# A change to a kernel

A Trainium2 kernel in raw Bass for eight cores. Each change is traced through the code before it is run; then its result is given, and at the end why.

## The inputs

From the reference program:

~~~python
kernel_name = 'mk_seq_postln_d1_jaxref_1024_e2a92d'
~~~

The reference program's inputs, by name, type and shape, before any split over the cores:

~~~text
L0_attn_x: float32 [1, 16384, 1024]
L0_attn_time_mix_k: float32 [1, 1, 1024]
L0_attn_time_mix_v: float32 [1, 1, 1024]
L0_attn_time_mix_r: float32 [1, 1, 1024]
L0_attn_time_decay: float32 [16, 64]
L0_attn_time_first: float32 [16, 64]
L0_attn_Wk: float32 [1024, 1024]
L0_attn_Wv: float32 [1024, 1024]
L0_attn_Wr: float32 [1024, 1024]
L0_attn_Wo: float32 [1024, 1024]
L0_attn_ln_g: float32 [1024]
L0_attn_ln_b: float32 [1024]
L0_ffn_gate_w: float32 [8, 1024]
L0_ffn_w_up: float32 [8, 2048, 1024]
L0_ffn_w_down: float32 [8, 1024, 2048]
L0_ffn_expert_bias: float32 [8]
~~~

## The kernel

This version passes the check below. Parts that the changes do not touch are left out, as marked.

~~~python
import contextlib
import numpy as np
import concourse.bass as bass
import concourse.mybir as mybir
from concourse.bass_utils import run_bass_kernel_spmd
F32 = mybir.dt.float32
BF16 = mybir.dt.bfloat16
I32 = mybir.dt.int32
U8 = mybir.dt.uint8
AF = mybir.ActivationFunctionType
ALU = mybir.AluOpType
AX = mybir.AxisListType
NCORES = 8
C = 1024
KC = 8
TC = 2048
WARM = 512
TT = 512
NT = 1 + TC // TT
NE = 8
HID = 2048
HC = HID // 128
LN_EPS = 1e-5
NEG = -1e30
NSUB = TC // 128
QE = 8192
NSLOT = 8
RING = 8
NRE = 4
NYB = 8
NPAIR = 23
SPLIT = 12
NBLK = 2 * NPAIR
ORDER = [u for i in range(SPLIT) for u in (i, NPAIR - 1 - i)][:NPAIR]
assert sorted(ORDER) == list(range(NPAIR))
FIRST = [2 * _n for _n in range(NPAIR + 1)]
NLIST = NPAIR
CST = {}
_n = 0
for _name, _w in (("tmk", 8), ("tmv", 8), ("tmr", 8), ("td", 8), ("tf", 8), ("g", 8), ("b", 8),
                  ("gate", 64), ("ident", 128), ("eb", 32), ("pri", 32), ("ebase", 32),
                  ("p", 1), ("sub", 16), ("iota", 128), ("k256", 64), ("lt", 72), ("eq", 8), ("j", 1), ("j1", 1),
                  ("iota1", NBLK), ("erow", 128), ("wrow", 16), ("e2k", 8)):
    CST[_name] = (_n, _n + _w)
    _n += _w
CSTW = _n
class Signal:
    def __init__(self, sem, known):
        self.sem = sem
        self.known = known
        self.found = {}
        self.n = 0
    def up(self, *event, step=1):
        self.n += step
        self.found[event] = self.n
        return self.sem, step
    def at(self, *event):
        return self.known[event] if self.known is not None else 1
def view(t, first, *dims, partitions=128):
    return bass.AP(t, first, [[t.shape[1], partitions], *[list(d) for d in dims]])
SIGNALS = ("p_k", "p_v", "p_r", "p_stat", "p_wo", "p_round", "p_logit", "p_rank", "p_setup", "p_count", "p_tok",
           "p_up", "p_dn", "p_xt",
           "a_dec", "a_k", "a_osq", "a_cvec", "a_setup", "a_sq", "a_root", "a_x1b", "a_x1", "a_gt", "a_score",
           "a_relu", "a_xt", "a_ss", "a_sd", "a_out",
           "v_tm", "v_mixk", "v_mixv", "v_mixr", "v_kv", "v_scan", "v_state", "v_wkv", "v_o",
           "v_gb", "v_wo", "v_st", "v_z", "v_ln", "v_mask", "v_pre", "v_dst", "v_hot", "v_tok", "v_tab", "v_fin", "v_h", "v_yb",
           "v_z1", "v_z2", "v_nm", "v_set",
           "g_d", "g_x")
LOADS = ("d_cst", "d_cstb", "d_wk", "d_wv", "d_wr", "d_wo", "d_x", "d_x1",
         "d_xr0", "d_xr1", "d_xr2", "d_xr3", "d_x1in", "d_out", "d_y")
def build_once(known):
    nc = bass.Bass("TRN2", target_bir_lowering=False)
    xt_d = nc.dram_tensor("xt", [NT, 128, KC * (TT + 1)], F32, kind="ExternalInput").ap()
    xr_d = nc.dram_tensor("xr", [TC, C], F32, kind="ExternalInput").ap()
    wk_d = nc.dram_tensor("wk", [128, KC * C], F32, kind="ExternalInput").ap()
    wv_d = nc.dram_tensor("wv", [128, KC * C], F32, kind="ExternalInput").ap()
    wr_d = nc.dram_tensor("wr", [128, KC * C], F32, kind="ExternalInput").ap()
    wo_d = nc.dram_tensor("wo", [128, KC * C], F32, kind="ExternalInput").ap()
    wx_d = nc.dram_tensor("wx", [NE * 16 * 128, QE // 4], F32, kind="ExternalInput").ap()
    cst_d = nc.dram_tensor("cst", [128, CSTW], F32, kind="ExternalInput").ap()
    cstb_d = nc.dram_tensor("cstb", [128, 384], F32, kind="ExternalInput").ap()
    out_d = nc.dram_tensor("out", [TC, C], F32, kind="ExternalOutput").ap()
    x1_d = nc.dram_tensor("x1", [TC, C], BF16, kind="Internal").ap()
    y_d = nc.dram_tensor("y", [NBLK * 128, C], BF16, kind="Internal").ap()
    st = contextlib.ExitStack()
    with st:
        def sb(name, shape, dt):
            return st.enter_context(nc.sbuf_tensor(name, shape, dt))
        W8 = sb("W8", [128, NSLOT * QE * 2], U8)
        XTN = KC * (TT + 1)
        F8 = sb("F8", [128, 4 * XTN + 6 * 8192 + 4096], U8)
        CONST = sb("CONST", [128, CSTW], F32)
        CONSTB = sb("CONSTB", [128, 384], BF16)
        DEC = sb("DEC", [128, KC], F32)
        STATE = sb("STATE", [128, KC], F32)
        SMALL = sb("SMALL", [128, 96], F32)
        MASK1 = sb("MASK1", [128, NSUB * NE], BF16)
        MASK2 = sb("MASK2", [128, NSUB * NE], BF16)
        PRE = sb("PRE", [128, 32], BF16)
        CUM = sb("CUM", [128, NE], BF16)
        BOTH = sb("BOTH", [128, 32], BF16)
        D1 = sb("D1", [128, NSUB], F32)
        D2 = sb("D2", [128, NSUB], F32)
        LOI = sb("LOI", [128, 16], I32)
        HILO = sb("HILO", [128, 16], F32)
        TOKS = sb("TOKS", [128, 256], F32)
        HIGH = sb("HIGH", [128, 8 * 128], BF16)
        PI1 = sb("PI1", [128, NSUB], I32)
        PI2 = sb("PI2", [128, NSUB], I32)
        WW1 = sb("WW1", [128, NSUB], F32)
        WW2 = sb("WW2", [128, NSUB], F32)
        RT = sb("RT", [128, 320], F32)
        EX = sb("EX", [128, 112], F32)
        TOK = sb("TOK", [128, 128], F32)
        ONEHOT = sb("ONEHOT", [128, NBLK], F32)
        IDX = sb("IDX", [128, NBLK], I32)
        GROUP = sb("GROUP", [128, 2 * NPAIR], F32)
        LASTS = sb("LASTS", [128, 6 * NSUB], F32)
        def c(name, a=0, b=None):
            lo, hi = CST[name]
            return CONST[:, lo + a:(hi if b is None else lo + b)]
        TRI = CONSTB[:, 0:128]
        ONEB = CONSTB[:, 128:256]
        IDB = CONSTB[:, 256:384]
        IDF = c("ident")
        SL = 2 * QE
        SLOT = [W8[:, i * SL:(i + 1) * SL].bitcast(BF16) for i in range(NSLOT)]
        WKT, WVT, WRT, WOT = [w.rearrange("p (k m) -> p k m", k=KC) for w in SLOT[0:4]]
        O = W8[:, 4 * SL:4 * SL + 8192].bitcast(BF16).rearrange("p (k t) -> p k t", k=KC)
        OSQ = W8[:, 4 * SL + 8192:5 * SL].bitcast(BF16).rearrange("p (k t) -> p k t", k=KC)
        GB = W8[:, 3 * SL + 8192:3 * SL + 12288].bitcast(F32).rearrange("p (k m) -> p k m", k=KC)
        SUMS = W8[:, 3 * SL + 12288:4 * SL].bitcast(F32)
        PICKG, PICKB, ONES = [W8[:, 3 * SL + 6144 + 512 * i:3 * SL + 6656 + 512 * i].bitcast(F32) for i in range(3)]
        ZX = W8[:, 5 * SL:6 * SL].bitcast(F32).rearrange("p (j c) -> p j c", j=4)
        X1B = W8[:, 6 * SL:6 * SL + 8192].bitcast(BF16).rearrange("p (n c) -> p n c", n=4)
        GT = W8[:, 6 * SL + 8192:6 * SL + 12288].bitcast(F32).rearrange("p (k t) -> p k t", k=KC)
        LOW = W8[:, 6 * SL + 12288:7 * SL].bitcast(BF16).rearrange("p (n r) -> p n r", n=8)
        WOS = W8[:, 5 * SL:7 * SL].bitcast(F32).rearrange("p (k m) -> p k m", k=KC)
        KB, KV, A, D = [[W8[:, 7 * SL + 4096 * n + 2048 * i:7 * SL + 4096 * n + 2048 * (i + 1)].bitcast(F32)
                         for i in range(2)] for n in range(4)]
        XT = F8[:, 0:4 * XTN].bitcast(F32).rearrange("p (k t) -> p k t", k=KC)
        MK, MV, MR = [[F8[:, 4 * XTN + (2 * i + b) * 8192:4 * XTN + (2 * i + b + 1) * 8192].bitcast(BF16)
                       .rearrange("p (k t) -> p k t", k=KC) for b in range(2)] for i in range(3)]
        CV = F8[:, 4 * XTN + 49152:4 * XTN + 53248].bitcast(F32)
        MEANW = CV
        XG = F8[:, 0:16384].bitcast(BF16).rearrange("p (n c) -> p n c", n=RING)
        XTT = [F8[:, 16384 + 4096 * i:20480 + 4096 * i].bitcast(BF16).rearrange("p (k t) -> p k t", k=KC)
               for i in range(2)]
        HT = [F8[:, 24576 + 8192 * i:32768 + 8192 * i].bitcast(BF16).rearrange("p (k t) -> p k t", k=HC)
              for i in range(2)]
        RE = [F8[:, 40960 + 1024 * i:41984 + 1024 * i].bitcast(BF16) for i in range(NRE)]
        YB = [F8[:, 45056 + 2048 * i:47104 + 2048 * i].bitcast(BF16) for i in range(NYB)]
        WIDX = F8[:, 61440:61440 + 64 * NPAIR].bitcast(I32)
        JUNK = F8[:, 40960:45056].bitcast(BF16)
        YA = W8[:, 4 * SL:8 * SL].bitcast(BF16).rearrange("p (n c) -> p n c", n=2 * NSUB)
        X1L = [F8[:, o:o + 2048].bitcast(BF16) for o in [2048 * i for i in range(12)] + [32768 + 2048 * i for i in range(4)]]
        OUT = W8[:, 0:4 * SL].bitcast(F32).rearrange("p (n c) -> p n c", n=NSUB)
        U = [st.enter_context(nc.psum_tensor(f"U{i}", [128, 1024], F32)) for i in range(4)]
        P = [U[i // 2][:, (i % 2) * 512:(i % 2) * 512 + 512] for i in range(8)]
        PB = [p.bitcast(BF16) for p in P]
        sg = {s: Signal(st.enter_context(nc.semaphore(s)), known and known[s]) for s in SIGNALS}
        sem = {s: st.enter_context(nc.semaphore(s)) for s in LOADS}
        wsem = [st.enter_context(nc.semaphore(f"w{i}")) for i in range(NSLOT)]
        gsem = [st.enter_context(nc.semaphore(f"rows{s}")) for s in range(RING)]
        ysem = [st.enter_context(nc.semaphore(f"y{i}")) for i in range(NYB)]
        tsem = [st.enter_context(nc.semaphore(f"ya{i}")) for i in range(NSUB)]
        xrsem = [sem["d_xr0"], sem["d_xr1"], sem["d_xr2"], sem["d_xr3"]]
        def up(name, *event):
            return sg[name].up(*event)
        def at(name, *event):
            return sg[name].sem, sg[name].at(*event)
        def down_bank(n, half, b):
            return 5 + (4 * n + 2 * half + b) % 3
        V, S, T_, G, SY = nc.vector, nc.scalar, nc.tensor, nc.gpsimd, nc.sync
        blk = st.enter_context(nc.Block())
        LAST = NT - 1
        @blk.tensor
        def _(eng):
            def project(bank, w, x, mc):
                for kc in range(KC):
                    ins = T_.matmul(P[bank], w[:, kc, mc * 128:(mc + 1) * 128], x[:, kc, :],
                                    start=(kc == 0), stop=(kc == KC - 1))
                return ins
            def gate_round(t, m, bank):
                j, half = divmod(m, 2)
                eng.wait_ge(*at("a_x1", t, j))
                for i in range(4):
                    k = half * 4 + i
                    ins = T_.transpose(P[bank][:, i * 128:(i + 1) * 128],
                                       ZX[:, j, k * 128:(k + 1) * 128], IDF)
                ins.then_inc(*up("p_round", t, m))
            def logits(t, j):
                eng.wait_ge(*at("a_gt", t, 2 * j + 1))
                if t > 1 and j == 0:
                    eng.wait_ge(*at("a_score", t - 1))
                    eng.wait_ge(*at("v_dst", t - 1, "d"))
                for k in range(KC):
                    ins = T_.matmul(P[7][:, j * 8:(j + 1) * 8], GT[:, k, :],
                                    c("gate", k * 8, k * 8 + 8),
                                    start=(k == 0), stop=(k == KC - 1))
                ins.then_inc(*up("p_logit", t, j))
            def rank(t):
                eng.wait_ge(*at("v_pre", t))
                eng.wait_ge(*at("a_score", t))
                T_.matmul(P[7][:, 64:96], TRI, BOTH[:, :], start=True, stop=False)
                T_.matmul(P[7][:, 64:96], ONEB, PRE[:, :], start=False, stop=True
                          ).then_inc(*up("p_rank", t))
            def tokens(t):
                eng.wait_ge(*at("v_hot", t, "s"))
                for i in range(8):
                    ins = T_.matmul(P[1][:, 0:256], HIGH[:, i * 128:(i + 1) * 128], LOW[:, i, :],
                                    start=(i == 0), stop=(i == 7))
                ins.then_inc(*up("p_tok", t))
            def fold(mc):
                if mc == 0:
                    eng.wait_ge(sem["d_wo"], 16)
                    eng.wait_ge(*at("v_gb"))
                if mc < 4:
                    for kc in (2 * mc, 2 * mc + 1):
                        for n in range(2):
                            ins = T_.matmul(P[6 + n], GB[:, kc, :], WOS[:, kc, n * 512:(n + 1) * 512],
                                            start=(kc == 0), stop=(kc == KC - 1))
                    if mc == 3:
                        ins.then_inc(*up("p_setup", "sums"))
                elif mc in (5, 6):
                    eng.wait_ge(*at("a_setup", "sums" if mc == 5 else "mean"))
                    for n in range(2):
                        ins = T_.matmul(P[6 + n], PICKG if mc == 5 else PICKB, SUMS[:, n * 512:(n + 1) * 512],
                                        start=True, stop=True)
                    ins.then_inc(*up("p_setup", "g" if mc == 5 else "b"))
            def attention(t):
                b = t % 2
                for mc in range(KC):
                    if mc == 0:
                        eng.wait_ge(sem["d_wk"], 16)
                        eng.wait_ge(*at("v_mixk", t, KC - 1))
                    if t > 3 and mc == 1:
                        eng.wait_ge(*at("v_tok", t - 3))
                    if mc >= 2:
                        eng.wait_ge(*at("a_k", t, mc - 2))
                    elif t > 0:
                        eng.wait_ge(*at("a_k", t - 1, KC - 2 + mc))
                    if t > 1 and mc == 0:
                        eng.wait_ge(*at("v_st", t - 1, "mean"))
                    project(mc % 2, WKT, MK[b], mc).then_inc(*up("p_k", t, mc))
                    if mc == 0:
                        eng.wait_ge(sem["d_wv"], 16)
                        eng.wait_ge(*at("v_mixv", t, KC - 1))
                    if mc >= 2:
                        eng.wait_ge(*at("v_kv", t, mc - 2))
                    elif t > 0:
                        eng.wait_ge(*at("v_kv", t - 1, KC - 2 + mc))
                    if t > 1 and mc == 0:
                        eng.wait_ge(*at("v_z", t - 1, 2))
                    project(2 + mc % 2, WVT, MV[b], mc).then_inc(*up("p_v", t, mc))
                    if t > 0:
                        if mc == 0:
                            eng.wait_ge(sem["d_wr"], 16)
                            eng.wait_ge(*at("v_mixr", t, KC - 1))
                        if mc >= 2:
                            eng.wait_ge(*at("v_o", t, mc - 2))
                        if t > 1 and mc == 0:
                            eng.wait_ge(*at("v_z", t - 1, 3))
                        project(4 + mc % 2, WRT, MR[b], mc).then_inc(*up("p_r", t, mc))
                    if t == 1:
                        fold(mc)
                    if t > 1:
                        if mc > 0:
                            eng.wait_ge(*at("a_gt", t - 1, mc - 1))
                        if mc in (2, 4, 6):
                            logits(t - 1, mc // 2 - 1)
                        gate_round(t - 1, mc, 6)
                    if t > 2 and mc == 1:
                        rank(t - 2)
            def stats(t):
                eng.wait_ge(*at("v_o", t, KC - 1))
                eng.wait_ge(*at("a_osq", t, KC - 1))
                if t == 1:
                    eng.wait_ge(sem["d_cstb"], 16)
                for j in range(4):
                    for i, src in enumerate((O, OSQ)):
                        for kc in range(KC):
                            ins = T_.matmul(P[0][:, 2 * j + i:2 * j + i + 1],
                                            src[:, kc, j * 128:(j + 1) * 128], ONEB[:, 0:1],
                                            start=(kc == 0), stop=(kc == KC - 1))
                ins.then_inc(*up("p_stat", t))
            def out_proj(t):
                if t == 1:
                    eng.wait_ge(*at("v_wo", KC - 1))
                for j in range(4):
                    if j >= 2:
                        eng.wait_ge(*at("v_z", t, j - 2))
                    for n in range(2):
                        for kc in range(KC):
                            ins = T_.matmul(P[2 + 2 * (j % 2) + n], O[:, kc, j * 128:(j + 1) * 128],
                                            WOT[:, kc, n * 512:(n + 1) * 512],
                                            start=(kc == 0), stop=(kc == KC - 1))
                    ins.then_inc(*up("p_wo", t, j))
            attention(0)
            for t in range(1, NT):
                attention(t)
                if t > 1:
                    logits(t - 1, 3)
                stats(t)
                if t > 2:
                    tokens(t - 2)
                out_proj(t)
            rank(LAST - 1)
            for m in range(8):
                bank = (0, 2, 6)[m % 3]
                if m >= 3:
                    eng.wait_ge(*at("a_gt", LAST, m - 3))
                elif bank == 2:
                    eng.wait_ge(*at("v_z", LAST, 2))
                elif bank == 0:
                    eng.wait_ge(*at("v_st", LAST, "mean"))
                gate_round(LAST, m, bank)
                if m in (3, 5, 7):
                    logits(LAST, m // 2 - 1)
# ... lines 320 to 332 left out
            def rows_t(blk):
                eng.wait_ge(gsem[blk % RING], 16 * (blk // RING + 1))
                if blk >= 1:
                    eng.wait_ge(*at("a_xt", blk - 1))
                for k in range(KC):
                    ins = T_.transpose(PB[4][:, k * 128:(k + 1) * 128],
                                       XG[:, blk % RING, k * 128:(k + 1) * 128], IDB)
                ins.then_inc(*up("p_xt", blk))
            def weights(n, quarter):
                q = 4 * (n % 2) + quarter
                eng.wait_ge(wsem[q], 16 + 64 * (n // 2))
                return SLOT[q]
            def up_half(n, half):
# ... lines 346 to 348 left out
                for j in range(4 * half, 4 * half + 4):
                    if j >= 4:
                        eng.wait_ge(*at("a_relu", n, j - 4))
                    elif n > 0:
                        eng.wait_ge(*at("a_relu", n - 1, HC // 2 - 4 + j))
                    for hb in (2 * j, 2 * j + 1):
# ... lines 355 to 359 left out
            def down_half(n, half):
                w = weights(n, 2 + half).rearrange("p (k m) -> p k m", k=HC)
                for b in range(2):
                    if 4 * n + 2 * half + b >= 3:
                        eng.wait_ge(*at("v_yb", 4 * n + 2 * half + b - 3))
                    for k in range(HC):
                        ins = T_.matmul(P[down_bank(n, half, b)], HT[n % 2][:, k, b * 128:(b + 1) * 128],
                                        w[:, k, :], start=(k == 0), stop=(k == HC - 1))
                    ins.then_inc(*up("p_dn", n, b, half))
# ... lines 369 to 383 left out
        def _(eng):
            def mix(t, kc, name, dst, tm):
                if kc == 0 and t >= 2:
                    eng.wait_ge(*at({"v_mixk": "p_k", "v_mixv": "p_v", "v_mixr": "p_r"}[name], t - 2, KC - 1)) \
                        if not (name == "v_mixr" and t == 2) else None
                eng.wait_ge(*at("g_d", t, kc))
                V.scalar_tensor_tensor(dst[t % 2][:, kc, :], D[kc % 2], c(tm, kc, kc + 1),
                                       XT[:, kc, 0:TT], ALU.mult, ALU.add
                                       ).then_inc(*up(name, t, kc))
            def mixes(t, kc, which):
                if "k" in which:
                    mix(t, kc, "v_mixk", MK, "tmk")
                if "v" in which:
                    mix(t, kc, "v_mixv", MV, "tmv")
                if "r" in which and t > 0:
                    mix(t, kc, "v_mixr", MR, "tmr")
            def chain(t, mc):
# ... lines 401 to 410 left out
                V.tensor_tensor_scan(A[i], view(DEC, mc, [0, TT]), KV[i],
                                     STATE[:, mc:mc + 1] if t > 0 else 0.0, ALU.mult, ALU.add
                                     ).then_inc(*up("v_scan", t, mc))
                if nxt:
# ... lines 415 to 423 left out
                if t > 0:
                    if t > 1 and mc == 0:
                        eng.wait_ge(*at("p_wo", t - 1, 3))
                    eng.wait_ge(*at("v_wkv", t, mc))
# ... lines 428 to 430 left out
            def fold():
                eng.wait_ge(*at("a_setup", "mean"))
                eng.wait_ge(*at("p_setup", "b"))
                for kc in range(KC):
                    V.scalar_tensor_tensor(WOT[:, kc, :], WOS[:, kc, :], c("g", kc, kc + 1), MEANW,
                                           ALU.mult, ALU.subtract).then_inc(*up("v_wo", kc))
# ... lines 437 to 450 left out
            def zed(t, j):
                eng.wait_ge(*at("p_wo", t, j))
                eng.wait_ge(*at("g_x", t, j))
                V.scalar_tensor_tensor(ZX[:, j, :], U[1 + j % 2][:, :], RSTD0[:, j:j + 1], ZX[:, j, :],
                                       ALU.mult, ALU.add, accum_out=SMALL[:, 32 + j:33 + j]
                                       ).then_inc(*up("v_z", t, j))
            def norm1(t, j):
                s_, ss, mean, var, std, rstd, nmr, sq = [SMALL[:, 32 + 4 * i + j:33 + 4 * i + j]
                                                         for i in range(8)]
                eng.wait_ge(*at("v_z", t, j))
                V.tensor_scalar(mean, s_, 1.0 / C, None, ALU.mult).then_inc(*up("v_ln", t, j, "m"))
                eng.wait_ge(*at("a_sq", t, j))
                eng.wait_ge(*at("v_ln", t, j, "m"))
                V.tensor_tensor(sq, mean, mean, ALU.mult).then_inc(*up("v_ln", t, j, "sq"))
                V.tensor_scalar(var, ss, 1.0 / C, LN_EPS, ALU.mult, ALU.add
                                ).then_inc(*up("v_ln", t, j, "e"))
                eng.wait_ge(*at("v_ln", t, j, "e"))
                V.tensor_tensor(var, var, sq, ALU.subtract).then_inc(*up("v_ln", t, j, "v"))
            def norm1b(t, j):
                s_, ss, mean, var, std, rstd, nmr, sq = [SMALL[:, 32 + 4 * i + j:33 + 4 * i + j]
                                                         for i in range(8)]
                eng.wait_ge(*at("a_root", t, j))
                V.reciprocal(rstd, std).then_inc(*up("v_ln", t, j, "r"))
                eng.wait_ge(*at("v_ln", t, j, "r"))
                V.scalar_tensor_tensor(nmr, mean, -1.0, rstd, ALU.mult, ALU.mult
                                       ).then_inc(*up("v_ln", t, j, "n"))
            SC = RT[:, 0:32]
            BI, EQ, PR, B2, DD, TM, TN = [RT[:, 32 * i:32 * i + 32] for i in range(1, 8)]
            M1, F1 = RT[:, 256:260], RT[:, 260:264]
            def by_e(a):
                return a.rearrange("p (j e) -> p j e", j=4)
            def spread(a, first, n=NE, j=4):
                return view(a, first, [1, j], [0, n])
# ... lines 484 to 496 left out
            def masks(t):
# ... lines 498 to 512 left out
                for j in range(1, 5):
                    dst = PRE[:, 8 * j:8 * j + 8] if j < 4 else CUM[:, :]
                    ins = V.tensor_tensor(dst, PRE[:, 8 * j - 8:8 * j], BOTH[:, 8 * j - 8:8 * j],
                                          ALU.add)
                    if j < 4:
                        ins.then_inc(*up("v_mask", t, "p", j))
                        eng.wait_ge(*at("v_mask", t, "p", j))
                    else:
                        ins.then_inc(*up("v_pre", t))
                for i, (m, ww) in enumerate(((MASK1, WW1), (MASK2, WW2))):
# ... lines 523 to 527 left out
            def places(t):
# ... lines 529 to 543 left out
                V.tensor_scalar(LOI[:, 8:16], LOI[:, 0:8], 127, None, ALU.bitwise_and
                                ).then_inc(*up("v_dst", t, "and"))
                eng.wait_ge(*at("v_dst", t, "and"))
                V.tensor_copy(HILO[:, 0:8], LOI[:, 8:16]).then_inc(*up("v_dst", t, "lo"))
                eng.wait_ge(*at("v_dst", t, "lo"))
# ... lines 549 to 564 left out
                for i in range(2):
                    V.tensor_tensor(LOW[:, 4 * i:4 * i + 4, 128:256], LOW[:, 4 * i:4 * i + 4, 128:256],
                                    view(CONST, CST["sub"][0] + 4 * t - 4, [1, 4], [0, 128]), ALU.mult
                                    ).then_inc(*up("v_hot", t, "s") if i else up("v_hot", t, "s0"))
            def add_tokens(t):
                eng.wait_ge(*at("p_tok", t))
                if t == 1:
                    V.tensor_copy(TOKS[:, :], P[1][:, 0:256]).then_inc(*up("v_tok", t))
                else:
                    eng.wait_ge(*at("v_tok", t - 1))
                    V.tensor_tensor(TOKS[:, :], TOKS[:, :], P[1][:, 0:256], ALU.add
                                    ).then_inc(*up("v_tok", t))
# ... lines 577 to 579 left out
            eng.wait_ge(*at("v_set", 1))
            eng.wait_ge(sem["d_cst"], 16)
            for kc in range(KC):
                V.tensor_scalar(GB[:, kc, 0:64], ONES[:, 0:64], c("g", kc, kc + 1), None, ALU.mult
# ... lines 584 to 594 left out
            for t in range(1, NT):
                for mc in range(KC):
                    chain(t, mc)
                    if t == 1 and mc == 6:
                        fold()
                    if mc == 1 and t > 2:
                        places(t - 2)
                norm0(t)
# ... lines 603 to 622 left out
            ROWS, PAIRS, BEFORE, BASE, SEL = 0, 8, 17, 25, 33
            def ex(first, n=8):
                return EX[:, first:first + n]
# ... lines 626 to 648 left out
            AT, LEFT, PLACE = [ex(SEL + 2 + i, 1) for i in range(3)]
# ... lines 650 to 666 left out
            def pairs(first, a, b):
                return GROUP[:, first + a:first + b]
            FROM, SKIP, N = 0, NPAIR, NPAIR - 1
# ... lines 670 to 688 left out
            def tables():
                V.scalar_tensor_tensor(ex(BASE), ex(BEFORE), 256.0, c("e2k"), ALU.mult, ALU.subtract
                                       ).then_inc(*up("v_fin", "base"))
                eng.wait_ge(*at("v_fin", "base"))
            def positions(a, m, d, pi):
                V.tensor_tensor(P8, view(m, 0, [8, NSUB], [1, 8]), view(EX, BASE, [0, NSUB], [1, 8]), ALU.mult
                                ).then_inc(*up("v_fin", a, "x"))
                eng.wait_ge(*at("v_fin", a, "x"))
                V.tensor_reduce(RT[:, 128:128 + NSUB], P8, AX.X, ALU.add).then_inc(*up("v_fin", a, "base"))
                eng.wait_ge(*at("v_fin", a, "base"))
                V.tensor_tensor(pi[:, :], RT[:, 128:128 + NSUB], d[:, :], ALU.add
                                ).then_inc(*up("v_fin", a, "pos"))
                eng.wait_ge(*at("v_fin", a, "pos"))
            def squares(n):
                for j in range(HC // 2):
                    eng.wait_ge(*at("a_relu", n, j))
                    if n > 1 and j == 0:
                        eng.wait_ge(*at("p_dn", n - 2, 1, 1))
                    V.tensor_tensor(HT[n % 2][:, 2 * j:2 * j + 2, :].rearrange("p k t -> p (k t)"),
                                    RE[j % NRE], RE[j % NRE], ALU.mult).then_inc(*up("v_h", n, j))
            def rows_out(n, half, b):
                blk = FIRST[n] + b
                eng.wait_ge(*at("p_dn", n, b, half))
                if half == 0 and blk >= NYB:
                    eng.wait_ge(ysem[blk % NYB], 16 * (blk // NYB))
                V.tensor_copy(YB[blk % NYB][:, 512 * half:512 * half + 512], P[down_bank(n, half, b)]
                              ).then_inc(*up("v_yb", 4 * n + 2 * half + b))
# ... lines 716 to 732 left out
            eng.wait_ge(*at("v_fin", "w2", 1))
            eng.wait_ge(sem["d_x1in"], 32)
            def col(k, i):
                return LASTS[:, k * NSUB + i:k * NSUB + i + 1]
            def sum_a(i):
                eng.wait_ge(tsem[i], 32)
                V.scalar_tensor_tensor(OUT[:, i, :], YA[:, 2 * i, :], WW1[:, i:i + 1], X1L[i],
                                       ALU.mult, ALU.add).then_inc(*up("v_z1", i))
            def sum_b(i):
                eng.wait_ge(*at("v_z1", i))
                V.scalar_tensor_tensor(OUT[:, i, :], YA[:, 2 * i + 1, :], WW2[:, i:i + 1], OUT[:, i, :],
                                       ALU.mult, ALU.add, accum_out=col(0, i)
                                       ).then_inc(*up("v_z2", i))
# ... lines 746 to 758 left out
            def scales(i):
                eng.wait_ge(*at("a_sd", i))
                V.reciprocal(col(5, i), col(4, i)).then_inc(*up("v_nm", i, "r"))
                eng.wait_ge(*at("v_nm", i, "r"))
                V.scalar_tensor_tensor(col(3, i), col(2, i), -1.0, col(5, i), ALU.mult, ALU.mult
                                       ).then_inc(*up("v_nm", i, "n"))
# ... lines 765 to 774 left out
        def _(eng):
            STD = SMALL[:, 12:16]
            VAR = SMALL[:, 8:12]
            def k_copy(t, mc):
                eng.wait_ge(*at("p_k", t, mc))
                if mc >= 2:
                    eng.wait_ge(*at("v_kv", t, mc - 2))
                elif t > 0:
                    eng.wait_ge(*at("v_kv", t - 1, KC - 2 + mc))
                S.activation(KB[mc % 2], P[mc % 2], AF.Copy).then_inc(*up("a_k", t, mc))
            def o_square(t, mc):
                eng.wait_ge(*at("v_o", t, mc))
                if t > 1 and mc == 0:
                    eng.wait_ge(*at("p_stat", t - 1))
                S.activation(OSQ[:, mc, :], O[:, mc, :], AF.Square).then_inc(*up("a_osq", t, mc))
            def gate_copy(t, m, bank):
                half = m % 2
                eng.wait_ge(*at("p_round", t, m))
                if m >= 2:
                    eng.wait_ge(*at("p_logit", t, m // 2 - 1))
                elif t > 1:
                    eng.wait_ge(*at("p_logit", t - 1, 3))
                S.activation(GT[:, 4 * half:4 * half + 4, :].rearrange("p k t -> p (k t)"), P[bank],
                             AF.Copy).then_inc(*up("a_gt", t, m))
            def score(t):
                eng.wait_ge(*at("p_logit", t, 3))
                if t > 1:
                    eng.wait_ge(*at("v_mask", t - 1, "ww", 1))
                S.activation(RT[:, 0:32], U[3][:, 512:544], AF.Sigmoid).then_inc(*up("a_score", t))
            def small(k, j):
                return SMALL[:, 32 + 4 * k + j:33 + 4 * k + j]
            def square(t, j):
                eng.wait_ge(*at("v_z", t, j))
                if t > 1:
                    eng.wait_ge(sem["d_x1"], 16 * 4 * (t - 1))
                S.activation(X1B[:, j, :], ZX[:, j, :], AF.Square, accum_out=small(1, j)
                             ).then_inc(*up("a_sq", t, j))
                eng.wait_ge(*at("v_ln", t, j, "v"))
                S.activation(small(4, j), small(3, j), AF.Sqrt).then_inc(*up("a_root", t, j))
            def normal(t, j):
                eng.wait_ge(*at("v_ln", t, j, "n"))
                eng.wait_ge(*at("a_sq", t, j))
                S.activation(X1B[:, j, :], ZX[:, j, :], AF.Identity, bias=small(6, j), scale=small(5, j)
                             ).then_inc(*up("a_x1b", t, j))
                S.activation(ZX[:, j, :], ZX[:, j, :], AF.Identity, bias=small(6, j), scale=small(5, j)
                             ).then_inc(*up("a_x1", t, j))
            eng.wait_ge(sem["d_cst"], 16)
            S.activation(DEC[:, :], c("td"), AF.Exp).then_inc(*up("a_dec"))
            for mc in range(KC):
                k_copy(0, mc)
            for t in range(1, NT):
                for mc in range(KC):
                    k_copy(t, mc)
                    if t > 1 and mc > 0:
                        gate_copy(t - 1, mc - 1, 6)
                    if t == 1 and mc == 4:
                        eng.wait_ge(*at("p_setup", "sums"))
                        S.activation(SUMS, U[3][:, :], AF.Copy).then_inc(*up("a_setup", "sums"))
                    if t == 1 and mc == 5:
                        eng.wait_ge(*at("p_setup", "g"))
                        S.activation(MEANW, U[3][:, :], AF.Copy).then_inc(*up("a_setup", "mean"))
                    if mc > 0:
                        o_square(t, mc - 1)
                if t > 1:
                    gate_copy(t - 1, 7, 6)
                o_square(t, KC - 1)
                if t == 1:
                    eng.wait_ge(*at("p_setup", "b"))
                    eng.wait_ge(*at("v_wo", KC - 1))
                    S.activation(CV, U[3][:, :], AF.Copy).then_inc(*up("a_cvec"))
                if t > 1:
                    score(t - 1)
                eng.wait_ge(*at("v_st", t, "var"))
                S.activation(STD, VAR, AF.Sqrt).then_inc(*up("a_root", t, "o"))
                square(t, 0)
                square(t, 1)
                normal(t, 0)
                square(t, 2)
                normal(t, 1)
                square(t, 3)
                normal(t, 2)
                normal(t, 3)
            for m in range(8):
                gate_copy(LAST, m, (0, 2, 6)[m % 3])
                if m == 4:
                    S.activation(SMALL[:, 80:81], SMALL[:, 32:33], AF.Sigmoid)
            score(LAST)
            def relu(n, j):
                eng.wait_ge(*at("p_up", n, j))
                if j >= NRE:
                    eng.wait_ge(*at("v_h", n, j - NRE))
                elif n > 0:
                    eng.wait_ge(*at("v_h", n - 1, HC // 2 - NRE + j))
                S.activation(RE[j % NRE], P[j % 4], AF.Relu).then_inc(*up("a_relu", n, j))
            def rows_t(n, b):
                blk = FIRST[n] + b
                eng.wait_ge(*at("p_xt", blk))
                if n >= 2 and b == 0:
                    eng.wait_ge(*at("p_up", n - 2, HC // 2 - 1))
                S.activation(XTT[n % 2][:, :, b * 128:(b + 1) * 128],
                             PB[4].rearrange("p (k t) -> p k t", k=KC), AF.Copy
                             ).then_inc(*up("a_xt", blk))
            for b in range(2):
                rows_t(0, b)
            for n in range(NLIST):
                for j in range(HC // 2):
                    relu(n, j)
                if n + 1 < NLIST:
                    for b in range(2):
                        rows_t(n + 1, b)
            def col(k, i):
                return LASTS[:, k * NSUB + i:k * NSUB + i + 1]
            for i in range(NSUB + 1):
                if i < NSUB:
                    eng.wait_ge(*at("v_z2", i))
                    S.activation(JUNK[:, 1024 * (i % 2):1024 * (i % 2) + 1024], OUT[:, i, :], AF.Square,
                                 accum_out=col(1, i)).then_inc(*up("a_ss", i))
                    eng.wait_ge(*at("v_nm", i, "v"))
                    S.activation(col(4, i), col(1, i), AF.Sqrt).then_inc(*up("a_sd", i))
                if i > 0:
                    eng.wait_ge(*at("v_nm", i - 1, "n"))
                    S.activation(OUT[:, i - 1, :], OUT[:, i - 1, :], AF.Identity, bias=col(3, i - 1),
                                 scale=col(5, i - 1)).then_inc(*up("a_out", i - 1))
        @blk.gpsimd
        def _(eng):
            def delta(t, kc):
                if kc == 0:
                    eng.wait_ge(sem["d_x"], 16 * (t + 1))
                if kc >= 2:
                    eng.wait_ge(*at("v_mixk" if t == 0 else "v_mixr", t, kc - 2))
                    if t == 0:
                        eng.wait_ge(*at("v_mixv", t, kc - 2))
                elif t > 0:
                    eng.wait_ge(*at("v_mixv" if t == 1 else "v_mixr", t - 1, KC - 2 + kc))
                G.tensor_tensor(D[kc % 2], XT[:, kc, 1:TT + 1], XT[:, kc, 0:TT], ALU.subtract
                                ).then_inc(*up("g_d", t, kc))
            def residual(t, j):
                eng.wait_ge(xrsem[j], 16 * t)
                if t == 1 and j == 0:
                    eng.wait_ge(*at("a_cvec"))
                G.tensor_tensor(ZX[:, j, :], ZX[:, j, :], CV, ALU.add).then_inc(*up("g_x", t, j))
            def preload(which, quarter):
                q, row = 4 * which + quarter, 2048 * (7 * which) + 512 * quarter
                G.dma_start(SLOT[q].rearrange("p (k c) -> p k c", k=4),
                            wx_d[row:row + 512, :].rearrange("(k p) c -> p k c", p=128)
                            ).then_inc(wsem[q], 16)
            def load(n, quarter):
                q = 4 * (n % 2) + quarter
                eng.wait_ge(*at(*(("p_up", n - 2, 3), ("p_up", n - 2, 7), ("p_dn", n - 2, 1, 0),
                       ("p_dn", n - 2, 1, 1))[quarter]))
                for k in range(4):
                    col = 16 * ORDER[n] + 4 * quarter + k
                    G.indirect_dma_start(SLOT[q][:, k * 2048:(k + 1) * 2048], None, wx_d,
                                         bass.IndirectOffsetOnAxis(WIDX[:, col:col + 1], 0),
                                         bounds_check=LAST_ROW, oob_is_err=False
                                         ).then_inc(wsem[q], 16)
            def gather(n):
                for b in range(2):
                    blk = FIRST[n] + b
                    if blk >= RING:
                        eng.wait_ge(*at("p_xt", blk - RING))
                    col = 2 * ORDER[n] + b
                    G.indirect_dma_start(XG[:, blk % RING, :], None, x1_d,
                                         bass.IndirectOffsetOnAxis(IDX[:, col:col + 1], 0)
                                         ).then_inc(gsem[blk % RING], 16)
            LAST_ROW = G.to_reg(NE * 16 * 128 - 1)
            G.dma_start(CONSTB[:, :], cstb_d).then_inc(sem["d_cstb"], 16)
            G.dma_start(WKT, wk_d.rearrange("p (k m) -> p k m", k=KC)).then_inc(sem["d_wk"], 16)
            G.dma_start(WVT, wv_d.rearrange("p (k m) -> p k m", k=KC)).then_inc(sem["d_wv"], 16)
            for kc in range(KC):
                delta(0, kc)
            G.dma_start(WRT, wr_d.rearrange("p (k m) -> p k m", k=KC)).then_inc(sem["d_wr"], 16)
            for kc in range(KC):
                delta(1, kc)
            for t in range(1, NT):
                for kc in range(KC):
                    if t + 1 < NT:
                        delta(t + 1, kc)
                for j in range(4):
                    residual(t, j)
            eng.wait_ge(*at("p_r", LAST, KC - 1))
            for quarter in range(3):
                preload(0, quarter)
            eng.wait_ge(*at("p_wo", LAST, 3))
            preload(0, 3)
            preload(1, 0)
            eng.wait_ge(*at("v_tab", "idx"))
            eng.wait_ge(sem["d_x1"], 16 * 16)
            for n in range(2):
                gather(n)
            eng.wait_ge(*at("p_round", LAST, 7))
            preload(1, 1)
            eng.wait_ge(*at("p_tok", LAST))
            preload(1, 2)
            eng.wait_ge(*at("v_o", LAST, KC - 1))
            preload(1, 3)
            for n in range(2, 4):
                gather(n)
            eng.wait_ge(*at("v_tab", "widx"))
            for quarter in range(2):
                load(2, quarter)
            for n in range(3, NLIST + 1):
                if n < NLIST:
                    load(n, 0)
                    load(n, 1)
                if n + 1 < NLIST:
                    gather(n + 1)
                load(n - 1, 2)
                load(n - 1, 3)
            eng.wait_ge(*at("p_xt", NBLK - 1))
            eng.wait_ge(*at("p_up", NLIST - 1, HC // 2 - 1))
            G.dma_start(F8[:, 0:24576].bitcast(BF16).rearrange("p (n c) -> p n c", n=12),
                        x1_d[0:1536, :].rearrange("(n p) c -> p n c", p=128)).then_inc(sem["d_x1in"], 16)
            eng.wait_ge(*at("p_dn", NLIST - 2, 1, 1))
            G.dma_start(F8[:, 32768:40960].bitcast(BF16).rearrange("p (n c) -> p n c", n=4),
                        x1_d[1536:2048, :].rearrange("(n p) c -> p n c", p=128)).then_inc(sem["d_x1in"], 16)
            eng.wait_ge(*at("p_dn", NLIST - 1, 1, 1))
            eng.wait_ge(*at("v_fin", "b", "pos"))
            for i in range(NYB):
                eng.wait_ge(ysem[i], 16 * len(range(i, NBLK, NYB)))
            for i in range(NSUB):
                for k, pi in enumerate((PI1, PI2)):
                    G.indirect_dma_start(YA[:, 2 * i + k, :], None, y_d,
                                         bass.IndirectOffsetOnAxis(pi[:, i:i + 1], 0)
                                         ).then_inc(tsem[i], 16)
            for i in range(NSUB):
                eng.wait_ge(tsem[i], 32)
        @blk.sync
        def _(eng):
            def x_load(t):
                SY.dma_start(XT, xt_d[t].rearrange("p (k t) -> p k t", k=KC)).then_inc(sem["d_x"], 16)
            SY.dma_start(CONST[:, :], cst_d).then_inc(sem["d_cst"], 16)
            x_load(0)
            eng.wait_ge(*at("v_mixk", 0, KC - 1))
            eng.wait_ge(*at("v_mixv", 0, KC - 1))
            x_load(1)
            SY.dma_start(WOS, wo_d.rearrange("p (k m) -> p k m", k=KC)).then_inc(sem["d_wo"], 16)
            eng.wait_ge(*at("v_mixk", 1, KC - 1))
            eng.wait_ge(*at("v_mixv", 1, KC - 1))
            eng.wait_ge(*at("v_mixr", 1, KC - 1))
            x_load(2)
            for t in range(1, NT):
                for j in range(4):
                    if t == 1:
                        eng.wait_ge(*at("v_wo", KC - 1))
                    else:
                        eng.wait_ge(*at("p_round", t - 1, 2 * j + 1))
                    r = (t - 1) * TT + j * 128
                    SY.dma_start(ZX[:, j, :], xr_d[r:r + 128, :]).then_inc(xrsem[j], 16)
                if t + 2 < NT:
                    eng.wait_ge(*at("v_mixr", t + 1, KC - 1))
                    x_load(t + 2)
                for j in range(4):
                    eng.wait_ge(*at("a_x1b", t, j))
                    r = (t - 1) * TT + j * 128
                    SY.dma_start(x1_d[r:r + 128, :], X1B[:, j, :]
                                 ).then_inc(sem["d_x1"], 16)
            for n in range(NLIST):
                for b in range(2):
                    blk, place = FIRST[n] + b, 2 * ORDER[n] + b
                    eng.wait_ge(*at("v_yb", 4 * n + 2 + b))
                    SY.dma_start(y_d[place * 128:(place + 1) * 128, :], YB[blk % NYB]
                                 ).then_inc(ysem[blk % NYB], 16)
            for i in range(NSUB):
                eng.wait_ge(*at("a_out", i))
                SY.dma_start(out_d[i * 128:(i + 1) * 128, :], OUT[:, i, :]).then_inc(sem["d_out"], 16)
            eng.wait_ge(sem["d_out"], 16 * NSUB)
            for i in range(NYB):
                eng.wait_ge(ysem[i], 16 * len(range(i, NBLK, NYB)))
    return nc, {s: sg[s].found for s in SIGNALS}
def build_nc():
    _, counts = build_once(None)
    nc, again = build_once(counts)
    assert counts == again
    return nc
_NC_CACHE = {}
def _get_nc():
    if "nc" not in _NC_CACHE:
        _NC_CACHE["nc"] = build_nc()
    return _NC_CACHE["nc"]
def kernel(L0_attn_x, L0_attn_time_mix_k, L0_attn_time_mix_v, L0_attn_time_mix_r,
           L0_attn_time_decay, L0_attn_time_first, L0_attn_Wk, L0_attn_Wv,
           L0_attn_Wr, L0_attn_Wo, L0_attn_ln_g, L0_attn_ln_b, L0_ffn_gate_w,
           L0_ffn_w_up, L0_ffn_w_down, L0_ffn_expert_bias):
    x = np.asarray(L0_attn_x, dtype=np.float32).reshape(NCORES * TC, C)
    def put(name, value):
        lo, hi = CST[name]
        cst[:, lo:hi] = value
    def vec(v):
        return np.asarray(v, np.float32).reshape(KC, 128).T
    cst = np.zeros((128, CSTW), np.float32)
    put("tmk", vec(L0_attn_time_mix_k))
    put("tmv", vec(L0_attn_time_mix_v))
    put("tmr", vec(L0_attn_time_mix_r))
    put("td", vec(L0_attn_time_decay))
    put("tf", vec(L0_attn_time_first))
    put("g", vec(L0_attn_ln_g))
    put("b", vec(L0_attn_ln_b))
    gate = np.asarray(L0_ffn_gate_w, np.float32)
    put("gate", gate.T.reshape(KC, 128, NE).transpose(1, 0, 2).reshape(128, KC * NE))
    put("ident", np.eye(128, dtype=np.float32))
    put("eb", np.tile(np.asarray(L0_ffn_expert_bias, np.float32).reshape(1, NE), (1, 4)))
    put("pri", np.tile(NE - np.arange(NE), 4)[None, :])
    put("ebase", np.tile(TC * np.arange(NE), 4)[None, :])
    put("p", np.arange(128)[:, None])
    put("sub", np.arange(NSUB)[None, :])
    put("iota", np.arange(128)[None, :])
    over = np.tile(256 * np.arange(8), (NE, 1))
# ... lines 1083 to 1085 left out
    for e in range(NE):
        if e < NE // 2:
            lt[e, 0:e] = 1
        else:
            lt[e, e:NE] = -1
            lt[e, NE] = 1
    put("lt", lt.reshape(1, -1))
    put("eq", np.repeat(np.eye(NE), 16, axis=0))
    put("j", np.tile(np.arange(16), NE)[:, None])
    put("j1", 1 + np.tile(np.arange(16), NE)[:, None])
# ... lines 1096 to 1101 left out
    def chunks(w):
        r, n = w.shape
        return np.ascontiguousarray(w.reshape(r // 128, 128, n).transpose(1, 0, 2).reshape(128, -1))
    def square(w):
        return chunks(np.asarray(w, np.float32).T)
# ... lines 1107 to 1134 left out
~~~

## The check

Each version is built for the chip and then run in the instruction-level simulator with its race detector on. The run must end, and the outputs must be finite and agree with the reference within bounds. A version can fail by a data race, a semaphore race, a deadlock, NaN or inf, wrong values, a read of memory that it has not written, or a refusal by the build. The simulator fills memory that was never written with NaN and refuses most reads of bytes that still belong to an earlier tile.

## Change 1, to the kernel above

~~~diff
--- before.py
+++ after.py
@@ -231,8 +231,9 @@
             def attention(t):
                 b = t % 2
                 for mc in range(KC):
+                    if t == 0 and mc in (0, KC // 2):
+                        eng.wait_ge(sem["d_wk"], 16 if mc == 0 else 32)
                     if mc == 0:
-                        eng.wait_ge(sem["d_wk"], 16)
                         eng.wait_ge(*at("v_mixk", t, KC - 1))
                     if t > 3 and mc == 1:
                         eng.wait_ge(*at("v_tok", t - 3))
@@ -243,8 +244,9 @@
                     if t > 1 and mc == 0:
                         eng.wait_ge(*at("v_st", t - 1, "mean"))
                     project(mc % 2, WKT, MK[b], mc).then_inc(*up("p_k", t, mc))
+                    if t == 0 and mc in (0, KC // 2):
+                        eng.wait_ge(sem["d_wv"], 16 if mc == 0 else 32)
                     if mc == 0:
-                        eng.wait_ge(sem["d_wv"], 16)
                         eng.wait_ge(*at("v_mixv", t, KC - 1))
                     if mc >= 2:
                         eng.wait_ge(*at("v_kv", t, mc - 2))
@@ -898,8 +900,10 @@
         @blk.gpsimd
         def _(eng):
             def delta(t, kc):
-                if kc == 0:
-                    eng.wait_ge(sem["d_x"], 16 * (t + 1))
+                if t == 0 and kc in (0, KC // 2):
+                    eng.wait_ge(sem["d_x"], 16 if kc == 0 else 32)
+                elif kc == 0:
+                    eng.wait_ge(sem["d_x"], 16 * (t + 2))
                 if kc >= 2:
                     eng.wait_ge(*at("v_mixk" if t == 0 else "v_mixr", t, kc - 2))
                     if t == 0:
@@ -939,8 +943,12 @@
                                          ).then_inc(gsem[blk % RING], 16)
             LAST_ROW = G.to_reg(NE * 16 * 128 - 1)
             G.dma_start(CONSTB[:, :], cstb_d).then_inc(sem["d_cstb"], 16)
-            G.dma_start(WKT, wk_d.rearrange("p (k m) -> p k m", k=KC)).then_inc(sem["d_wk"], 16)
-            G.dma_start(WVT, wv_d.rearrange("p (k m) -> p k m", k=KC)).then_inc(sem["d_wv"], 16)
+            for m in (0, C // 2):
+                G.dma_start(WKT[:, :, m:m + C // 2],
+                            wk_d.rearrange("p (k m) -> p k m", k=KC)[:, :, m:m + C // 2]).then_inc(sem["d_wk"], 16)
+            for m in (0, C // 2):
+                G.dma_start(WVT[:, :, m:m + C // 2],
+                            wv_d.rearrange("p (k m) -> p k m", k=KC)[:, :, m:m + C // 2]).then_inc(sem["d_wv"], 16)
             for kc in range(KC):
                 delta(0, kc)
             G.dma_start(WRT, wr_d.rearrange("p (k m) -> p k m", k=KC)).then_inc(sem["d_wr"], 16)
@@ -1004,7 +1012,10 @@
             def x_load(t):
                 SY.dma_start(XT, xt_d[t].rearrange("p (k t) -> p k t", k=KC)).then_inc(sem["d_x"], 16)
             SY.dma_start(CONST[:, :], cst_d).then_inc(sem["d_cst"], 16)
-            x_load(0)
+            for k in (0, KC // 2):
+                SY.dma_start(XT[:, k:k + KC // 2, :],
+                             xt_d[0].rearrange("p (k t) -> p k t", k=KC)[:, k:k + KC // 2, :]
+                             ).then_inc(sem["d_x"], 16)
             eng.wait_ge(*at("v_mixk", 0, KC - 1))
             eng.wait_ge(*at("v_mixv", 0, KC - 1))
             x_load(1)
~~~

### Trace

1. The diff, in its order.
 - `attention`, K side: at t = 0 the tensor queue waits `d_wk` for 16 at mc = 0 and 32 at mc = 4; the wait for t > 0 is gone.
 - `attention`, V side: the same for `d_wv`.
 - `delta`: at t = 0 gpsimd waits `d_x` for 16 at kc = 0 and 32 at kc = 4; at t ≥ 1, kc = 0 it waits 16·(t + 2).
 - gpsimd queue: the WKT and WVT loads become two DMAs each, column halves 0:512 and 512:1024 of every k; both halves add 16 to one semaphore.
 - sync queue: `x_load(0)` becomes two DMAs into XT, k = 0:4 and k = 4:8, each adding 16 to `d_x`.

2. Shapes and legality. XT is `[128, 8, 513]` F32; a half is `[128, 4, 513]` on both sides, plain and same-dtype, issued from sync. A WKT half is `[128, 8, 512]` BF16 from `[128, 8, 512]` F32, a cast, issued from gpsimd, where the Trainium skill's DMA page puts casts. Partition is dim 0 and the last dim is contiguous. Together the halves cover the former destinations exactly. No buffer grows and no name is new. Nothing here for the builder to refuse.

3. Which bytes do the readers need? `project(mc % 2, WKT, MK[b], mc)` reads columns mc·128 to mc·128 + 127 of every k. For mc = 0..3 that is 0..511, the first half; mc = 4 starts at 512, the second half, after the wait for 32. `delta(0, kc)` reads `XT[:, kc, ...]`: kc = 0..3 lies in the first half, kc = 4..7 in the second. The intended split matches its readers.

4. Do the totals agree? On `d_x`, t = 0 adds 32, then `x_load(1)` brings 48, `x_load(2)` 64, `x_load(3)` 80, `x_load(4)` 96. `delta(1, 0)` waits 16·3 = 48, `delta(2, 0)` 64, `delta(4, 0)` 96. Each target equals the running total. `d_wk` and `d_wv` end at 32 and the last waits ask for 32. No wait exceeds what arrives, so the new constants cause no hang.

5. Does dropping the wait for t > 0 lose anything? `attention(1)` runs on the same queue after `attention(0)`, which already waited for 32 on both semaphores. Those waits would be met already. Also, `x_load(1)` overwrites XT only after `v_mixk` and `v_mixv` at (0, 7). `mix` waits on `g_d` for its own kc, so the vector reads of XT come after `delta`'s wait. Those orders stand.

6. Now the first of the two waits on `d_x`. The sync queue issues
`SY.dma_start(XT[:, k:k + KC // 2, :], ...).then_inc(sem["d_x"], 16)` for k = 0 and then k = 4, with no wait between. Both are in flight together. gpsimd does
`eng.wait_ge(sem["d_x"], 16 if kc == 0 else 32)`. Question: does a value of 16 mean that the half with k = 0..3 has landed?

7. The Trainium skill's DMA page says that a DMA's 16 is a count of engines that finish independently, each posting +1 when its own share has landed; that completion is not FIFO per issuing engine; and that two DMAs in flight sharing a semaphore can let a wait pass before the earlier one has fully landed. A value: with 128 partitions k = 16 engines take part. If engine 0 is behind on half A while engines 1 to 15 have posted for A, the count is 15. Engine 1 then posts for half B and the count is 16, with engine 0's partitions of A (0..3 and 32..35) still missing. The strongly ordered write orders only earlier writes of that same engine, so it says nothing about engine 0. The wait for 16 can therefore be met by increments of either DMA.

8. Is there any other order that saves `delta(0, 0)`? At kc = 0 the only wait in `delta` for t = 0 is this one; the `kc >= 2` wait on `v_mixk` and `v_mixv` comes later. The gpsimd instructions before it are the weight DMA issues, which do not touch XT. Nothing else waits on the k = 0 half. The subtraction may read XT bytes still being written.

9. The same test on the weights. The two WKT halves are issued back to back on gpsimd, both adding to `d_wk`; the tensor queue's wait for 16 at mc = 0 has the same ambiguity, and the two WVT halves repeat it on `d_wv`. The waits for 32 at mc = 4 and kc = 4 are sound, since 32 requires every increment of both.

10. Does the kernel rely on partial counts elsewhere? `d_x` used to have one load in flight, since `x_load(1)` follows mixes that depend on `delta(0, ...)`. `wsem` waits for 16 + 64·(n // 2), whole groups of four. `d_x1in` gets two DMAs and is waited at 32 only; `tsem` at 32 of 32. `d_x1` at 64·(t − 1) asks for whole earlier tiles, and the first store of tile t follows `a_x1b` at (t, 0), behind that very wait. So the intermediate wait with a second DMA outstanding is new with this change.

11. Weighing. Totals, shapes and coverage hold, and no deadlock follows. What fails is three intermediate waits, on `d_x`, `d_wk` and `d_wv`, each satisfiable by increments of two unordered DMAs. A race on the data of XT, WKT and WVT follows from it, but the fault sits in the semaphore, and `d_x` at 16 is among the first waits met. Wrong values would need an unlucky schedule; the ambiguity itself is present on every one. The forecast is a semaphore race. The remaining doubt is whether the detector treats two DMAs of one queue as ordered, which the skill does not support.

Verdict before the run: it fails with a semaphore race (chance of passing: 8 in 100).

### Result

The version failed with a semaphore race.

~~~text
SemaphoreRace: Pool (I-10738) waits for semaphore $165 d_x >= 16, which can be met by SP (I-11526) (incremented it to 16) and also by SP (I-11527) (incremented it to 32): on hardware the wait may pass after either.
~~~

## Trying a fix

Steps 6 to 9 found it: Pool's wait for `d_x >= 16` can be met by I-11526 or I-11527, the two SP halves. `d_wk` and `d_wv` carry the same slip. Each first half needs its own semaphore, which keeps the early start that serialising the halves would lose.

~~~diff
--- before.py
+++ after.py
@@ -68,5 +68,6 @@
            "g_d", "g_x")
 LOADS = ("d_cst", "d_cstb", "d_wk", "d_wv", "d_wr", "d_wo", "d_x", "d_x1",
-         "d_xr0", "d_xr1", "d_xr2", "d_xr3", "d_x1in", "d_out", "d_y")
+         "d_xr0", "d_xr1", "d_xr2", "d_xr3", "d_x1in", "d_out", "d_y",
+         "d_wk0", "d_wv0", "d_x0")
 def build_once(known):
     nc = bass.Bass("TRN2", target_bir_lowering=False)
@@ -233,5 +234,5 @@
                 for mc in range(KC):
                     if t == 0 and mc in (0, KC // 2):
-                        eng.wait_ge(sem["d_wk"], 16 if mc == 0 else 32)
+                        eng.wait_ge(sem["d_wk0" if mc == 0 else "d_wk"], 16)
                     if mc == 0:
                         eng.wait_ge(*at("v_mixk", t, KC - 1))
@@ -246,5 +247,5 @@
                     project(mc % 2, WKT, MK[b], mc).then_inc(*up("p_k", t, mc))
                     if t == 0 and mc in (0, KC // 2):
-                        eng.wait_ge(sem["d_wv"], 16 if mc == 0 else 32)
+                        eng.wait_ge(sem["d_wv0" if mc == 0 else "d_wv"], 16)
                     if mc == 0:
                         eng.wait_ge(*at("v_mixv", t, KC - 1))
@@ -902,7 +903,7 @@
             def delta(t, kc):
                 if t == 0 and kc in (0, KC // 2):
-                    eng.wait_ge(sem["d_x"], 16 if kc == 0 else 32)
+                    eng.wait_ge(sem["d_x0" if kc == 0 else "d_x"], 16)
                 elif kc == 0:
-                    eng.wait_ge(sem["d_x"], 16 * (t + 2))
+                    eng.wait_ge(sem["d_x"], 16 * (t + 1))
                 if kc >= 2:
                     eng.wait_ge(*at("v_mixk" if t == 0 else "v_mixr", t, kc - 2))
@@ -946,8 +947,10 @@
             for m in (0, C // 2):
                 G.dma_start(WKT[:, :, m:m + C // 2],
-                            wk_d.rearrange("p (k m) -> p k m", k=KC)[:, :, m:m + C // 2]).then_inc(sem["d_wk"], 16)
+                            wk_d.rearrange("p (k m) -> p k m", k=KC)[:, :, m:m + C // 2]
+                            ).then_inc(sem["d_wk" if m else "d_wk0"], 16)
             for m in (0, C // 2):
                 G.dma_start(WVT[:, :, m:m + C // 2],
-                            wv_d.rearrange("p (k m) -> p k m", k=KC)[:, :, m:m + C // 2]).then_inc(sem["d_wv"], 16)
+                            wv_d.rearrange("p (k m) -> p k m", k=KC)[:, :, m:m + C // 2]
+                            ).then_inc(sem["d_wv" if m else "d_wv0"], 16)
             for kc in range(KC):
                 delta(0, kc)
@@ -1016,5 +1019,5 @@
                 SY.dma_start(XT[:, k:k + KC // 2, :],
                              xt_d[0].rearrange("p (k t) -> p k t", k=KC)[:, k:k + KC // 2, :]
-                             ).then_inc(sem["d_x"], 16)
+                             ).then_inc(sem["d_x" if k else "d_x0"], 16)
             eng.wait_ge(*at("v_mixk", 0, KC - 1))
             eng.wait_ge(*at("v_mixv", 0, KC - 1))
~~~

Each wait now has a single DMA that can meet it. On `d_x` the second half brings 16 and `x_load(1)` 32, so `16 * (t + 1)` fits again, and `x_load(1)` follows mixes that follow the wait at kc = 4. The printed names make 114 semaphores, now 117; with `d_x` at 165 the highest is likely 216, below 256. A fault hidden behind the first message remains possible, but both halves cover what their readers touch, so a pass is likely. Chance of passing: 93 in 100.

The patched version passed the check.

The pass confirms that the `d_x` fault is gone; it tests no hunk alone and was not run on a chip. The patch cures the fault and gives up nothing. The semaphore could as well go to the second halves. The cause's "keeps the early start that serialising the halves would lose" is false for XT: if SP waited for the first half before issuing the second, `delta(0, 0)` could still start on the first half, and only the overlap of the two loads would go. For the weights it holds where they are issued now: a wait on the gpsimd queue between two weight halves would stand before `delta(0, 0)` and hold it back.

## Why change 1 failed

The rule is from the Trainium skill's DMA page: two DMAs in flight on one semaphore can let an early wait pass before the earlier DMA has landed. Before the change, each of these loads was one DMA, and the next load of XT was issued only after the mixes that follow the wait, so no second DMA could fill the count. On hardware the result could be wrong too, since the page reports stale data from this sharing in one test program on trn2; this kernel was not run on a chip here.

The trace in hindsight. The forecast of change 1 was right. Steps 6 to 8 decided it; step 7's count of 15 plus 1 is sound, and step 4's totals recount correctly. One slip is in step 8: "The gpsimd instructions before it are the weight DMA issues" omits `G.to_reg` and the `CONSTB` load, which touch no XT bytes either. The result settles step 11's doubt for this wait: the detector does not treat the increments of these two DMAs of one queue as ordered. Step 9's faults on `d_wk` and `d_wv` are absent from the patched version, which gives their first halves separate semaphores; whether the checker would have reported them is not shown. No deciding step rested on left-out lines.

To carry over. When one load is split into several DMAs so that a consumer can start on the first part, check whether any wait for a partial count has another DMA on the same semaphore in flight that was issued without waiting for the counted one; if so, that count does not identify what landed; a count that needs every outstanding increment, or a semaphore per part, does.
